# A change to a kernel

A Trainium2 kernel in raw Bass. Each change is traced through the code before it is run; then its result is given, and at the end why.

## The inputs

From the reference program:

~~~python
kernel_name = 'mk_seq_preln_d1_jaxref_r8_09df77'
_drawn_inputs = setup_inputs
def setup_inputs(seed: int=0):
    np.random.seed(seed)
    _w = jnp.asarray
    def _L0_attn_setup():
        import jax, jax.numpy as jnp
        import numpy as np
        HIDDEN = 512
        HEADS = 32
        D_K = HIDDEN // HEADS
        key = jax.random.key(seed)
        ks = jax.random.split(key, 5)
        scale = 1.0 / np.sqrt(HIDDEN)
        x = jax.random.normal(ks[0], (2, 256, HIDDEN), dtype=jnp.float32)
        w_q = jax.random.uniform(ks[1], (HIDDEN, HIDDEN), jnp.float32, -scale, scale)
        w_k = jax.random.uniform(ks[2], (HIDDEN, HIDDEN), jnp.float32, -scale, scale)
        w_v = jax.random.uniform(ks[3], (HIDDEN, HIDDEN), jnp.float32, -scale, scale)
        w_o = jax.random.uniform(ks[4], (HIDDEN, HIDDEN), jnp.float32, -scale, scale)
        return {'x': x, 'w_q': w_q, 'w_k': w_k, 'w_v': w_v, 'w_o': w_o}
    _L0_attn_in = _L0_attn_setup()
    def _L0_ffn_setup():
        import jax, jax.numpy as jnp
        import numpy as np
        import math
        SQRT7 = math.sqrt(7.0)
        EPS = 1e-05
        def int4_quant(x):
            beta = jnp.mean(jnp.abs(x), axis=-1, keepdims=True)
            x_q = jnp.clip(jnp.round(x * SQRT7 / (beta + EPS)), -8, 7)
            return x_q * (beta * SQRT7) / SQRT7
        def int8_quant(x):
            gamma = jnp.max(jnp.abs(x), axis=-1, keepdims=True)
            x_q = jnp.clip(jnp.round(x * 127.0 / (gamma + EPS)), -128, 127)
            return x_q * gamma / 127.0
        def bitlinear(x, w, scale):
            w_mean = jnp.mean(jnp.abs(w))
            w_q = jnp.clip(jnp.round(w / (w_mean + EPS)), -1.0, 1.0)
            w_eff = w_q * w_mean * scale
            return jnp.einsum('...i,oi->...o', x, w_eff)
        key = jax.random.key(seed)
        ks = jax.random.split(key, 4)
        H, I = (512, 1376)
        B, S = (2, 256)
        x = jax.random.normal(ks[0], (B, S, H), dtype=jnp.float32)
        w_gate = jax.random.uniform(ks[1], (I, H), jnp.float32, -1.0, 1.0) / np.sqrt(H)
        w_up = jax.random.uniform(ks[2], (I, H), jnp.float32, -1.0, 1.0) / np.sqrt(H)
        w_down = jax.random.uniform(ks[3], (H, I), jnp.float32, -1.0, 1.0) / np.sqrt(I)
        ones = jnp.ones((1,), jnp.float32)
        return {'x': x, 'w_gate': w_gate, 'w_up': w_up, 'w_down': w_down, 's_gate': ones, 's_up': ones, 's_down': ones}
    _L0_ffn_in = _L0_ffn_setup()
    _d = {'L0_attn_x': _L0_attn_in['x'], 'L0_attn_w_q': _L0_attn_in['w_q'], 'L0_attn_w_k': _L0_attn_in['w_k'], 'L0_attn_w_v': _L0_attn_in['w_v'], 'L0_attn_w_o': _L0_attn_in['w_o'], 'L0_ffn_w_gate': _L0_ffn_in['w_gate'], 'L0_ffn_w_up': _L0_ffn_in['w_up'], 'L0_ffn_w_down': _L0_ffn_in['w_down'], 'L0_ffn_s_gate': _L0_ffn_in['s_gate'], 'L0_ffn_s_up': _L0_ffn_in['s_up'], 'L0_ffn_s_down': _L0_ffn_in['s_down']}
    _x0 = _d['L0_attn_x']
    _d['L0_attn_x'] = jax.random.normal(jax.random.fold_in(jax.random.key(seed), 1), (2, 1024, 512), dtype=_x0.dtype)
    del _x0
    return _d
def setup_inputs(seed=0):
    import zlib
    import numpy as np
    out = dict(_drawn_inputs(seed))
    spreads = {}
    factors = {}
    for name, (base, spread) in spreads.items():
        noise = np.random.default_rng([zlib.crc32(name.encode()), seed]).standard_normal(out[name].shape)
        drawn = base * np.exp(spread * noise) if base else spread * noise
        out[name] = jnp.asarray(drawn.astype(out[name].dtype))
    for name, factor in factors.items():
        out[name] = (out[name] * factor).astype(out[name].dtype)
    return out
~~~

## The kernel

This version passes the check below. Parts that the changes do not touch are left out, as marked.

~~~python
from contextlib import ExitStack
import numpy as np
import concourse.bass as bass
from concourse import mybir
ALU = mybir.AluOpType
ACT = mybir.ActivationFunctionType
AX = mybir.AxisListType
F32 = mybir.dt.float32
BF16 = mybir.dt.bfloat16
P = 128
BATCH, SEQ, HID = 2, 1024, 512
HEADS, DK = 32, 16
INTER = 1376
LN_EPS = 1e-5
Q_EPS = 1e-5
SQRT7 = float(np.sqrt(7.0))
# ... lines 17 to 22 stand in the diff
SPB = HEADS // SH
GH = 4
# ... lines 25 to 35 stand in the diff
def build(nc, x, wqT, wkT, wvT, woT, wgT, wuT, wdT, s_gate, s_up, s_down, out):
    ctx = ExitStack()
    with ctx:
        def sb(name, shape, dt):
            return ctx.enter_context(nc.sbuf_tensor(name, shape, dt))
        def sem(name):
            return ctx.enter_context(nc.semaphore(name))
        parts_d = nc.dram_tensor("parts_d", [SUPERS, 2, 3 * DK, SH, SEQ], BF16, kind="Internal").ap()
        att_d = nc.dram_tensor("att_d", [BATCH, 2 * DK, SH, SPB, SEQ], F32, kind="Internal").ap()
        rden_d = nc.dram_tensor("rden_d", [BATCH, SH, SPB, SEQ], F32, kind="Internal").ap()
        XV = sb("XV", [P, 4, 4096], F32)
        QK = sb("QK", [P, 2, 2, GH, SEQ], BF16)
        PB = sb("PB", [P, 2, GH, HALF], F32)
        spl = sb("spl", [P, 2, 3, HALF], BF16)
        qk32 = sb("qk32", [P, 2, HALF], F32)
        Vg = sb("Vg", [P, 2, KEYT, GH, 32], F32)
        wqk = sb("wqk", [P, 2, KT, P], F32)
        wv = sb("wv", [P, KT, HID], F32)
        wo = sb("wo", [P, KT, HID], F32)
        OS = sb("OS", [P, 2, HALF], F32)
# ... lines 56 to 58 left out
        ident = sb("ident", [P, P], F32)
        identb = sb("identb", [P, P], BF16)
        ones = sb("ones", [P, P], F32)
        expo = sb("expo", [P, 4], F32)
        bst = sb("bst", [P, 4, 6], F32)
        bag = sb("bag", [P, 4, 2], F32)
        vpe = sb("vpe", [P, 4], F32)
        rstd = sb("rstd", [P, 4], F32)
# ... lines 67 to 72 left out
        wtot = sb("wtot", [P, 3], F32)
        wmean = sb("wmean", [P, 3], F32)
        wrec = sb("wrec", [P, 3], F32)
        wfac = sb("wfac", [P, 3], F32)
        srow = sb("srow", [1, 3], F32)
        scal = sb("scal", [P, 3], F32)
# ... lines 79 to 84 left out
        xin = PB[:, 0]
        xnr = PB[:, 1]
        stg = OS[:, :, :].rearrange("p s (k t) -> p s k t", k=KT)
        raw_g = QK[:, :, :, :, :].rearrange("p s q h t -> p (s q h t)").bitcast(F32)[:, 0:WCOL]
        raw_u = XV[:, 1:3, :].rearrange("p a n -> p (a n)")[:, 0:WCOL]
# ... lines 90 to 117 left out
        def xT(region, kt, start, n):
            if isinstance(region, int):
                return XV[:, region, kt * SEQ + start:kt * SEQ + start + n]
            return XV[:, 0:2, :].rearrange("p r n -> p (r n)")[:, bass.ds(region * 4096 + (kt * SEQ + start), n)]
        ps = ctx.enter_context(nc.psum_tensor("ps", [P, 8, 512], F32))
        x_in = [sem(f"x_in{r}") for r in range(4)]
        s_in, wv_in, wo_in, wq_in, wk_in = sem("s_in"), sem("wv_in"), sem("wo_in"), sem("wq_in"), sem("wk_in")
        raw_in = [sem(f"raw_in{w}") for w in range(3)]
        consts, ident_ok = sem("consts"), sem("ident_ok")
        bn_step, stats, var_ok, rs_ready = sem("bn_step"), sem("stats"), sem("var_ok"), sem("rs_ready")
        xn_ready, xt_psum, xt_stg, xt_copy = sem("xn_ready"), sem("xt_psum"), sem("xt_stg"), sem("xt_copy")
        v_psum, v_copy = sem("v_psum"), sem("v_copy")
        w_abs, w_tot, w_psum, w_fac, w_step = sem("w_abs"), sem("w_tot"), sem("w_psum"), sem("w_fac"), sem("w_step")
        w_round, w_min, w_tern, s_psum3 = sem("w_round"), sem("w_min"), sem("w_tern"), sem("s_psum3")
        job_psum, job_copy, job_split, spl_step = sem("job_psum"), sem("job_copy"), sem("job_split"), sem("spl_step")
        parts_out = [sem(f"parts_out{r}") for r in range(2)]
        stack_in = [sem(f"stack_in{s}") for s in range(2)]
        ones_set, vg_ready = sem("ones_set"), sem("vg_ready")
# ... lines 136 to 138 left out
        st_psum, probs, av_done = sem("st_psum"), sem("probs"), sem("av_done")
# ... lines 140 to 153 left out
        scal_ok, down_zero, waits_carried = sem("scal_ok"), sem("down_zero"), sem("waits_carried")
        block = ctx.enter_context(nc.Block())
        def own_wait(eng, semaphore, value):
            eng.wait_ge(semaphore, value)
            eng.sem_inc(waits_carried, 1)
        def first(n, limit):
            return isinstance(n, int) and n < limit
        def item_at(sup, unit, k):
            rest = 33 * unit + k - (1 if k < 8 and not (first(sup, 1) and unit == 0) else 0)
            return rest
        def rows_at(sup, unit):
            return 33 * unit + (40 if not (isinstance(sup, int) and sup == SUPERS - 1 and unit == 3) else 32)
        def step_items(step):
            found = []
            for j in range(4):
                n = (step + AHEAD) * 4 + j
                found.append((n // 128, n % 128 // 32, n % 32))
            return found
        def rows_unit(step):
            if step % KEYT != 6:
# ... lines 174 to 205 stand in the diff
            n = sup * 4 + job
            if k == 0:
                if half == 0:
                    pe.wait_ge((wq_in, wk_in)[qk], sup * 16 + 16)
                if not first(n, 1):
                    pe.wait_ge(job_copy, n)
            last = nc.tensor.matmul(ps[:, 7, :], wqk[:, qk, k, :], xT(region, k, half * HALF, HALF),
                                    start=(k == 0), stop=(k == KT - 1))
            if k == KT - 1:
                last.then_inc(job_psum, 1)
        def pe_scores(pe, sup, unit, k):
            slot, j = k // 4, k % 4
            qt, head, kh = slot // 2, (slot % 2) * 2 + j // 2, j % 2
            set_, half = unit // 2, unit % 2
            at = item_at(sup, unit, k)
            if k == 0 and half == 0:
                pe.wait_ge(stack_in[set_], sup * 96 + 96)
            if not (isinstance(sup, int) and sup * 132 + at < 2):
                pe.wait_ge(s_used, sup * 132 + (at - 1))
            nc.tensor.matmul(ps[:, 4 + at % 2, :],
                             QK[0:ROWS, set_, 0, head, half * HALF + qt * P:half * HALF + (qt + 1) * P],
                             QK[0:ROWS, set_, 1, head, kh * HALF:(kh + 1) * HALF],
                             start=True, stop=True).then_inc(s_psum, 1)
        def pe_max_rows(pe, sup, unit):
            at = rows_at(sup, unit)
            pe.wait_ge(nm_parts, sup * 4 + (unit + 1))
            pe.wait_ge(s_used, sup * 132 + (at - 1))
            dst = ps[0:3 * GH, 4 + at % 2, :].bitcast(BF16)
            for qt in range(4):
                last = nc.tensor.transpose(dst[:, qt * P:(qt + 1) * P],
                                           nmb[:, qt, :, :].rearrange("p a h -> p (a h)"), identb[:])
            last.then_inc(s_psum, 1)
        def pe_scoresT(pe, sup, step, pair):
            unit, kt = step // KEYT, step % KEYT
            set_, half = unit // 2, unit % 2
            if kt == 0 and pair == 0:
                pe.wait_ge(nm_in[half], sup * 32 + 16 * (set_ + 2))
            if step > 0:
                pe.wait_ge(probs, sup * (2 * STEPS) + (2 * step + pair - 1))
            for h2 in range(2):
                head = pair * 2 + h2
                last = nc.tensor.matmul(ps[:, 2 * pair + h2, :], QK[0:AUG, set_, 1, head, kt * P:(kt + 1) * P],
# ... lines 248 to 265 stand in the diff
                         for a, u, k in step_items(step)]
                items[0]()
# ... lines 268 to 285 stand in the diff
                pe.wait_ge(x2_ready, t)
            for g in range(SPB):
                last = nc.tensor.matmul(ps[:, 0, :], att[:, r % 2, g, :], wo[:, g, :],
                                        start=(g == 0), stop=(g == SPB - 1))
            last.then_inc(o_psum, 1)
        def pe_xq_transpose(pe, t, r):
            pe.wait_ge(xq_ready, t + 1)
            if not first(t, 2):
                pe.wait_ge(qt_copy, (t - 1) * 2)
            dst = ps[:, 1, :].bitcast(BF16)
            for k in range(KT):
                last = nc.tensor.transpose(dst[:, k * P:(k + 1) * P], xq[:, r % 2, k * P:(k + 1) * P], identb[:])
            last.then_inc(xq_psum, 1)
        def pe_gate_up(pe, t, r):
            pe.wait_ge(xq_copy, t + 1)
            for c in range(4):
                n = t * 4 + c
                for w, bank, ready, used in ((tg, 2, g_psum, rel_ready), (tu, 4, u_psum, h_ready)):
                    if not first(n, 2):
# ... lines 305 to 309 left out
        def pe_inner_transpose(pe, t, r):
# ... lines 311 to 313 left out
            for k in range(IT):
                n = P if k < IT - 1 else ILAST
                dst = ps[:, 6, :].bitcast(BF16)[0:n, k * P:(k + 1) * P] if k < 8 else \
# ... lines 317 to 329 left out
        def positions(run, eng, one):
            def at(p, r):
                def tile(delta):
                    t = p + delta
                    return (t, (r + delta) % 4) if not isinstance(t, int) or 0 <= t < TILES else None
# ... lines 335 to 337 left out
            with eng.Fori(0, 3) as m:
# ... lines 339 to 343 left out
            found = tile(delta)
            if found:
                do(*found)
        @block.tensor
# ... lines 348 to 373 stand in the diff
            pe_superunit(pe, SUPERS - 1, 1, True)
            pe.wait_ge(os_copy, 4 * SUPERS + 1)
            pe.wait_ge(s_used, 132 * SUPERS)
            pe.wait_ge(wo_in, 64)
            pe.wait_ge(w_tern, 12)
            pe.wait_ge(w_fac, 3)
            def one(tile):
                stage(tile, 0, lambda t, r: pe_gate_up(pe, t, r))
                stage(tile, -1, lambda t, r: pe_inner_transpose(pe, t, r))
                stage(tile, 2, lambda t, r: pe_attention_out(pe, t, r))
# ... lines 384 to 404 stand in the diff
            if not first(n, 2):
                act.wait_ge(job_split, n - 1)
            nc.scalar.activation(qk32[:, job % 2, :], ps[:, 7, :], ACT.Copy).then_inc(job_copy, 1)
        def act_abs(act, w, q):
            if q == 0:
                act.wait_ge(raw_in[w], 16 * (1, 1, 5)[w])
                if w == 2:
                    act.wait_ge(down_zero, 1)
            nc.scalar.activation(ternq(w, q), raw(w, q), ACT.Abs, accum_out=wsum[:, w, q:q + 1]).then_inc(w_abs, 1)
        def act_round(act, w, q):
            if q == 0:
                act.wait_ge(w_fac, w + 1)
            act.wait_ge(w_abs, 4 * w + q + 1)
            nc.scalar.activation(raw(w, q), raw(w, q), ACT.Identity, bias=magic[:], scale=wrec[:, w:w + 1])\
                .then_inc(w_round, 1)
        def act_exp(act, sup, step, pair):
            n = 2 * step + pair
            act.wait_ge(st_psum, sup * (2 * STEPS) + (n + 1))
            if pair == 0 and step > 1:
                act.wait_ge(av_done, sup * STEPS + (step - 1))
            nc.scalar.activation(PB[:, step % 2, 2 * pair:2 * pair + 2, :], ps[:, 2 * pair:2 * pair + 2, :],
                                 ACT.Exp, scale=1.0 / float(np.sqrt(DK))).then_inc(probs, 1)
        def act_sums(act, sup, unit):
            act.wait_ge(av_done, sup * STEPS + KEYT * (unit + 1))
            act.wait_ge(os_out[unit % 2], sup * 32 + 16 * (unit // 2 + 1))
            nc.scalar.activation(OS[:, unit % 2, :], ps[:, 6, :], ACT.Copy).then_inc(os_copy, 1)
# ... lines 431 to 450 left out
        def act_xq_copy(act, t, r):
# ... lines 452 to 454 left out
            nc.scalar.activation(xqT[:, r % 2].rearrange("p k t -> p (k t)"), ps[:, 1, :].bitcast(BF16)[:, 0:HID],
                                 ACT.Copy).then_inc(xq_copy, 1)
        def act_gate(act, t, r):
            for c in range(4):
# ... lines 459 to 462 left out
                nc.scalar.activation(rel[:, c % 2, :], ps[:, 2 + c % 2, 0:CH], ACT.Relu,
# ... lines 464 to 470 left out
        def act_inner_copy(act, t, r):
            act.wait_ge(qt_psum, t * 2 + 1)
            if not first(t, 1):
                act.wait_ge(d_psum, t)
            nc.scalar.activation(qiT[:, r % 2, 0:8, :].rearrange("p k t -> p (k t)"), ps[:, 6, :].bitcast(BF16),
                                 ACT.Copy).then_inc(qt_copy, 1)
            act.wait_ge(qt_psum, t * 2 + 2)
            src = ps[:, 1, :].bitcast(BF16)
            nc.scalar.activation(qiT[:, r % 2, 8:10, :].rearrange("p k t -> p (k t)"), src[:, 4 * P:6 * P], ACT.Copy)
            nc.scalar.activation(qiT[0:ILAST, r % 2, 10, :], src[0:ILAST, 6 * P:7 * P], ACT.Copy).then_inc(qt_copy, 1)
# ... lines 481 to 499 stand in the diff
            act.wait_ge(w_tern, 12)
            def one(tile):
                stage(tile, 0, lambda t, r: act_gate(act, t, r))
                stage(tile, -1, lambda t, r: act_inner_copy(act, t, r))
                stage(tile, 1, lambda t, r: act_abs_x(act, t, r))
# ... lines 505 to 545 stand in the diff
            nc.vector.tensor_tensor(wfac[:, w:w + 1], scal[:, w:w + 1], wmean[:, w:w + 1], ALU.mult)\
                .then_inc(w_step, 1)
            dve.wait_ge(w_step, 3 * w + 3)
            nc.vector.reciprocal(wrec[:, w:w + 1], wrec[:, w:w + 1]).then_inc(w_fac, 1)
        def dve_ternary(dve, w, q, order):
            dve.wait_ge(w_round, order + 1)
            nc.vector.tensor_scalar(ternq(w, q), raw(w, q), MAGIC, 1.0, ALU.subtract, ALU.min).then_inc(w_min, 1)
            dve.wait_ge(w_min, order + 1)
            nc.vector.tensor_scalar(ternq(w, q), ternq(w, q), -1.0, None, ALU.max).then_inc(w_tern, 1)
        def dve_max(dve, sup, unit, k):
# ... lines 556 to 559 left out
            if k == 0 and not (isinstance(sup, int) and sup * 4 + unit < 2):
                dve.wait_ge(nm_ready, sup * 4 + (unit - 1))
            nc.vector.tensor_reduce(mx[:, unit % 2, qt * 4 + head, kh:kh + 1], ps[:, 4 + at % 2, :], AX.X, ALU.max)\
# ... lines 563 to 589 left out
        def dve_x2(dve, t, r):
            dve.wait_ge(o_psum, t + 1)
            dve.wait_ge(xr_in[r], xr_count(t, r))
            nc.vector.tensor_tensor(xr[:, r, :], ps[:, 0, :], xr[:, r, :], ALU.add).then_inc(x2_ready, 1)
            dve.wait_ge(x2_ready, t + 1)
            nc.vector.bn_stats(bst[:, r, :], xr[:, r, :]).then_inc(f_bn, 1)
            own_wait(dve, f_bn, t + 1)
            nc.vector.bn_aggr(bag[:, r, :], bst[:, r, :]).then_inc(f_stats, 1)
        def dve_xh(dve, t, r):
# ... lines 599 to 601 left out
            nc.vector.tensor_scalar(xh[:, r % 2, :], xr[:, r, :], bag[:, r, 0:1], rstd[:, r:r + 1],
                                    ALU.subtract, ALU.mult).then_inc(xh_ready, 1)
        def dve_quant(dve, t, r):
# ... lines 605 to 615 left out
            nc.vector.tensor_scalar(bq[:, s, 2:3], bq[:, s, 1:2], SQRT7, None, ALU.mult).then_inc(q_step, 1)
            dve.wait_ge(q_step, n + 3)
            nc.vector.tensor_scalar(xh[:, s, :], xh[:, s, :], bq[:, s, 2:3], 7.0, ALU.mult, ALU.min).then_inc(q_step, 1)
# ... lines 619 to 623 left out
            nc.vector.tensor_scalar(xq[:, s, :], xh[:, s, :], MAGIC, None, ALU.subtract).then_inc(xq_ready, 1)
        def dve_inner(dve, t, r):
            for c in range(4):
# ... lines 627 to 631 left out
                nc.vector.tensor_tensor(hin[:, r % 2, c * CH:(c + 1) * CH], ps[:, 4 + c % 2, 0:CH], rel[:, c % 2, :],
                                        ALU.mult).then_inc(h_ready, 1)
        def dve_inner_scale(dve, t, r):
# ... lines 635 to 642 left out
            nc.vector.tensor_scalar(h[:, 1:2], agu[:, s, 1:2], -1.0, None, ALU.mult).then_inc(hm_step, 1)
# ... lines 644 to 646 left out
            nc.vector.tensor_scalar(h[:, 3:4], h[:, 0:1], h[:, 2:3], Q_EPS, ALU.mult, ALU.add).then_inc(hm_step, 1)
            nc.vector.tensor_scalar(h[:, 6:7], h[:, 0:1], h[:, 2:3], wfd[:, 0:1], ALU.mult, ALU.mult).then_inc(hm_step, 1)
# ... lines 649 to 651 left out
            nc.vector.tensor_scalar(h[:, 5:6], h[:, 4:5], agu[:, s, 1:2], 127.0, ALU.mult, ALU.mult).then_inc(hs_ready, 1)
        def dve_inner_quant(dve, t, r):
            dve.wait_ge(y_ready, t + 1)
            if not first(t, 2):
                dve.wait_ge(qt_psum, (t - 1) * 2)
            nc.vector.tensor_scalar(qi[:, r % 2, :], hin[:, r % 2, :], MAGIC, 127.0, ALU.subtract, ALU.min)\
                .then_inc(qi_ready, 1)
        def dve_out(dve, t, r):
            dve.wait_ge(d_psum, t + 1)
            if not first(t, 1):
                dve.wait_ge(out_done[(r - 1) % 4], xr_count(t - 1, (r - 1) % 4))
            nc.vector.scalar_tensor_tensor(out=outt[:, r % 2, :], in0=ps[:, 7, :], scalar=hm[:, r % 2, 6:7],
                                           in1=xr[:, r, :], op0=ALU.mult, op1=ALU.add).then_inc(o_ready, 1)
        def xr_count(t, r):
            return (t - r) * 4 + 16
        @block.vector
        def _(dve):
            dve.wait_ge(consts, 8)
# ... lines 670 to 687 stand in the diff
                dve_superunit(dve, i, False)
            dve_superunit(dve, SUPERS - 1, True)
            dve_reciprocal(dve, 0)
            for q in range(4):
                dve_ternary(dve, 2, q, 8 + q)
            nc.vector.tensor_scalar(wfd[:], wfac[:, 2:3], 1.0 / 127.0, None, ALU.mult).then_inc(scal_ok, 1)
            dve.wait_ge(scal_ok, 2)
# ... lines 695 to 707 left out
        def pool_split_job(pool, sup, job):
            n, s = sup * 4 + job, job % 2
            own_wait(pool, job_copy, n + 1)
            if not first(n, 2):
                own_wait(pool, parts_out[s], sup * 96 + 48 * (job // 2))
            cast(spl[:, s, 0, :], qk32[:, s, :]).then_inc(spl_step, 1)
            own_wait(pool, spl_step, n * 4 + 1)
            nc.gpsimd.tensor_tensor(qk32[:, s, :], qk32[:, s, :], spl[:, s, 0, :], ALU.subtract).then_inc(spl_step, 1)
            own_wait(pool, spl_step, n * 4 + 2)
            cast(spl[:, s, 1, :], qk32[:, s, :]).then_inc(spl_step, 1)
            own_wait(pool, spl_step, n * 4 + 3)
            nc.gpsimd.tensor_tensor(qk32[:, s, :], qk32[:, s, :], spl[:, s, 1, :], ALU.subtract).then_inc(spl_step, 1)
            own_wait(pool, spl_step, n * 4 + 4)
            cast(spl[:, s, 2, :], qk32[:, s, :]).then_inc(job_split, 1)
        def pool_split_max(pool, sup, unit):
            s = unit % 2
            n = sup * 16 + unit * 4
            own_wait(pool, nm_ready, sup * 4 + (unit + 1))
            if not (isinstance(sup, int) and sup * 4 + unit < 1):
                own_wait(pool, s_psum, sup * 132 + (rows_at(sup, unit - 1) + 1))
# ... lines 728 to 730 left out
            own_wait(pool, nm_step, n + 1)
            nc.gpsimd.tensor_tensor(w, v, nmb[:, :, 0, :], ALU.subtract).then_inc(nm_step, 1)
            own_wait(pool, nm_step, n + 2)
            cast(nmb[:, :, 1, :], w).then_inc(nm_step, 1)
            own_wait(pool, nm_step, n + 3)
            nc.gpsimd.tensor_tensor(w, w, nmb[:, :, 1, :], ALU.subtract).then_inc(nm_step, 1)
            own_wait(pool, nm_step, n + 4)
            cast(nmb[:, :, 2, :], w).then_inc(nm_parts, 1)
        def pool_values(pool, sup, set_, batch, group):
            if isinstance(batch, int):
                src = XV[:, 3 - batch, :].rearrange("p (k n) -> p k n", k=KEYT)
            else:
                flat = XV[:, 2:4, :].rearrange("p a n -> p (a n)")
                src = flat[:, bass.ds((1 - batch) * 4096, 4096)].rearrange("p (k n) -> p k n", k=KEYT)
            src = src[:, :, bass.ds(group * P + set_ * 64, 64)].rearrange("p k (h d) -> p k h d", h=GH)
            nc.gpsimd.tensor_copy(Vg[:, set_, :, :, 0:DK], src).then_inc(vg_ready, 1)
        def pool_superunit(pool, sup, batch, group, nbatch, ngroup, last):
# ... lines 748 to 752 left out
            for step in range(STEPS):
# ... lines 754 to 761 left out
                if step == 17 and not last:
                    own_wait(pool, av_done, sup * STEPS + 16)
                    pool_values(pool, sup + 1, 0, nbatch, ngroup)
            if not last:
                own_wait(pool, av_done, (sup + 1) * STEPS)
        def pool_att(pool, t, r):
# ... lines 768 to 783 left out
            if not first(t, 2):
                own_wait(pool, o_psum, t - 1)
            nc.gpsimd.tensor_tensor(att[:, r % 2, :, :], a, d, ALU.mult).then_inc(att_ready, 1)
        def pool_rstd(pool, t, r):
            own_wait(pool, f_stats, t + 1)
            nc.gpsimd.tensor_scalar(vpe[:, r:r + 1], bag[:, r, 1:2], LN_EPS, 1.0, ALU.add, ALU.mult).then_inc(f_var, 1)
            own_wait(pool, f_var, t + 1)
            nc.gpsimd.tensor_tensor(rstd[:, r:r + 1], vpe[:, r:r + 1], expo[:, r:r + 1], ALU.pow).then_inc(f_rs, 1)
        @block.gpsimd
        def _(pool):
            g = nc.gpsimd
            g.memset(ones[:], 1.0).then_inc(consts, 1)
            g.memset(expo[:], -0.5).then_inc(consts, 1)
            g.memset(magic[:], MAGIC).then_inc(consts, 1)
            g.memset(ident[:], 0.0).then_inc(consts, 1)
            g.memset(identb[:], 0.0).then_inc(consts, 1)
            g.memset(Vg[:, :, :, :, :], 1.0).then_inc(consts, 3)
            pool.wait_ge(consts, 8)
            for m in (ident, identb):
                g.affine_select(out=m[:], in_=m[:], compare_op=ALU.not_equal, fill=1.0, base=0,
                                pattern=[[-1, P]], channel_multiplier=1).then_inc(ident_ok, 1)
            def rstds(j):
                own_wait(pool, stats, j + 1)
                if not first(j, 1):
                    own_wait(pool, xn_ready, j * 4)
                g.tensor_scalar(vpe[:], bag[:, :, 1], LN_EPS, 1.0, ALU.add, ALU.mult).then_inc(var_ok, 1)
                own_wait(pool, var_ok, j + 1)
                g.tensor_tensor(rstd[:], vpe[:], expo[:], ALU.pow).then_inc(rs_ready, 1)
            rstds(0)
# ... lines 813 to 828 stand in the diff
                pool_superunit(pool, i, i // SPB, i % SPB, (i + 1) // SPB, (i + 1) % SPB, False)
            pool_superunit(pool, SUPERS - 1, 1, SPB - 1, 1, 0, True)
            def one(tile):
                stage(tile, 1, lambda t, r: pool_rstd(pool, t, r))
                stage(tile, 2, lambda t, r: pool_att(pool, t, r))
            positions(None, pool, one)
        def sp_parts_out(sp, sup, job):
            qk, half = job // 2, job % 2
            sp.wait_ge(job_split, sup * 4 + (job + 1))
            for part in range(3):
                dst = parts_d[sup, qk, part * DK:(part + 1) * DK, :, half * HALF:(half + 1) * HALF] if isinstance(sup, int) \
                    else parts_d[bass.ds(sup, 1), qk, part * DK:(part + 1) * DK, :, half * HALF:(half + 1) * HALF].rearrange("a d h t -> (a d) h t")
                sp.dma_start(dst.rearrange("d h t -> h d t"), spl[:, job % 2, part, :]).then_inc(parts_out[job % 2], 16)
        def sp_stack(sp, sup, set_):
            for r in range(2):
                sp.wait_ge(parts_out[r], sup * 96 + 96)
            def part(qk, lo, n):
                if isinstance(sup, int):
                    v = parts_d[sup, qk, lo * DK:(lo + n) * DK, set_ * GH:(set_ + 1) * GH, :]
                else:
                    v = parts_d[bass.ds(sup, 1), qk, lo * DK:(lo + n) * DK, set_ * GH:(set_ + 1) * GH, :].rearrange("a d h t -> (a d) h t")
                return v.rearrange("x h t -> x (h t)")
            def rows(qk, a, n):
                return QK[a * DK:(a + n) * DK, set_, qk, :, :].rearrange("x h t -> x (h t)")
            def load(dst, src):
                sp.dma_start(dst, src).then_inc(stack_in[set_], 16)
            load(rows(0, 0, 3), part(0, 0, 3))
            load(rows(1, 0, 3), part(1, 0, 1).unsqueeze(0).broadcast_to([3, DK, GH * SEQ]))
            load(rows(0, 3, 2), part(0, 0, 2))
            load(rows(1, 3, 2), part(1, 1, 1).unsqueeze(0).broadcast_to([2, DK, GH * SEQ]))
            load(rows(0, 5, 1), part(0, 0, 1))
            load(rows(1, 5, 1), part(1, 2, 1))
        def sp_max_rows(sp, sup, unit):
            set_, half = unit // 2, unit % 2
# ... lines 863 to 865 left out
        def sp_weights(sp, qk, group):
            w = (wqT, wkT)[qk].rearrange("(k p) n -> p k n", p=P)
            sp.dma_start(wqk[:, qk, :, :], w[:, :, bass.ds(group * P, P)]).then_inc((wq_in, wk_in)[qk], 16)
        def sp_sums_out(sp, sup, batch, group, unit):
            gl, half = unit // 2, unit % 2
            if isinstance(sup, int):
                dst = att_d[batch, :, gl * GH:(gl + 1) * GH, group, half * HALF:(half + 1) * HALF]
            else:
                dst = att_d.rearrange("b x h g t -> b g x h t")[bass.ds(batch, 1), bass.ds(group, 1)]\
                    .rearrange("b g x h t -> (b g x) h t")[:, gl * GH:(gl + 1) * GH, half * HALF:(half + 1) * HALF]
            sp.wait_ge(os_copy, sup * 4 + (unit + 2))
            sp.dma_start(dst.rearrange("x h t -> h x t"), OS[:, unit % 2, :]).then_inc(os_out[unit % 2], 16)
        def sp_superunit(sp, sup, batch, group, ngroup2, last):
# ... lines 879 to 895 left out
            if not last:
                sp.wait_ge(st_psum, sup * (2 * STEPS) + STEPS)
# ... lines 898 to 918 left out
        def sp_down_loads(sp):
            w = wdT[0:(IT - 1) * P, :].rearrange("(k p) n -> p k n", p=P)
            half = 2 * DQ
            for s, c0 in ((0, 0), (3, half)):
                k0, off = c0 // HID, c0 % HID
                dst, src_k, c = XV[:, s, 0:half], k0, 0
                if off:
                    sp.dma_start(dst[:, 0:HID - off], w[:, k0, off:HID]).then_inc(raw_in[2], 16)
                    c, src_k = HID - off, k0 + 1
                n = min((half - c) // HID, IT - 1 - src_k)
                sp.dma_start(dst[:, c:c + n * HID].rearrange("p (k n) -> p k n", n=HID), w[:, src_k:src_k + n, :])\
                    .then_inc(raw_in[2], 16)
                c, src_k = c + n * HID, src_k + n
                if src_k < IT - 1:
                    sp.dma_start(dst[:, c:half], w[:, src_k, 0:half - c]).then_inc(raw_in[2], 16)
                else:
                    sp.dma_start(dst[0:ILAST, c:half], wdT[(IT - 1) * P:, :]).then_inc(raw_in[2], 16)
        @block.sync
        def _(sp):
            for r in range(2):
                sp.sem_inc(os_out[r], 16)
# ... lines 940 to 971 stand in the diff
                sp_superunit(sp, i, i // SPB, i % SPB, (i + 2) % SPB, False)
            sp_superunit(sp, SUPERS - 1, 1, SPB - 1, 0, True)
            def rden(b):
                sp.wait_ge(den_rec, b + 1)
                sp.dma_start(rden_d[b].rearrange("h g (c t) -> (h g c) t", t=256), den[:, b, :]).then_inc(rden_out, 16)
                sp.wait_ge(rden_out, 16 * b + 16)
                for g in range(SPB):
                    sp.dma_start(rdn[:, b, g, :], rden_d[b, :, g, :].unsqueeze(0).broadcast_to([DK, SH, SEQ]))\
                        .then_inc(rdn_in[b], 16)
            for r in range(2):
                sp.dma_start(xr[:, r, :], xt[:, r, :]).then_inc(xr_in[r], 16)
# ... lines 983 to 989 left out
            def one(tile):
                def load(t, r):
# ... lines 992 to 995 left out
                    if isinstance(t, int):
                        sp.dma_start(xr[:, r, :], xt[:, t, :]).then_inc(xr_in[r], 16)
                    else:
                        sp.dma_start(xr[:, r:r + 1, :], xt[:, bass.ds(t, 1), :]).then_inc(xr_in[r], 16)
                def store(t, r):
# ... lines 1001 to 1003 left out
                    else:
                        sp.dma_start(ot[:, bass.ds(t, 1), :], outt[:, r % 2:r % 2 + 1, :]).then_inc(out_done[r], 16)
# ... lines 1006 to 1008 left out
            for r in range(4):
                sp.wait_ge(out_done[r], 4 * TILES)
# ... lines 1011 to 1029 left out
~~~

## The check

Each version is built for the chip and then run in the instruction-level simulator with its race detector on. The run must end, and the outputs must be finite and agree with the reference within bounds. A version can fail by a data race, a semaphore race, a deadlock, NaN or inf, wrong values, a read of memory that it has not written, or a refusal by the build. The simulator fills memory that was never written with NaN and refuses most reads of bytes that still belong to an earlier tile.

## Change 1, to the kernel above

~~~diff
--- before.py
+++ after.py
@@ -17,6 +17,7 @@
 MAGIC = 12582912.0
 TOK = BATCH * SEQ
 TILES = TOK // P
+BT = SEQ // P
 KT = HID // P
 SH = P // DK
 SUPERS = BATCH * HEADS // SH
@@ -25,11 +26,13 @@
 HALF = 512
 KEYT = SEQ // P
 STEPS = 4 * KEYT
+RAMP_TILE = 3
 AHEAD = 11
 ROWS = 6 * DK
 AUG = ROWS + 3
 IT = (INTER + P - 1) // P
 ILAST = INTER - (IT - 1) * P
+MEAN_BANK = (6, 6, 7)
 CH = INTER // 4
 WCOL = KT * INTER
 DCOL = IT * HID
@@ -174,32 +177,28 @@
                 return None
             u = step // KEYT + 1
             return (u // 4, u % 4)
-        def pe_tile_transpose(pe, j, r):
-            t = j * 4 + r
+        def pe_tile_transpose(pe, t):
             pe.wait_ge(xn_ready, t + 1)
-            if not first(t, 2):
-                pe.wait_ge(xt_stg, t - 1)
+            if t >= 2:
+                pe.wait_ge(xt_copy, t - 1)
             for k in range(KT):
-                last = nc.tensor.transpose(ps[:, r % 2, k * P:(k + 1) * P], xnr[:, r, k * P:(k + 1) * P], ident[:])
+                last = nc.tensor.transpose(ps[:, t % 2, k * P:(k + 1) * P], xnr[:, t % 4, k * P:(k + 1) * P], ident[:])
             last.then_inc(xt_psum, 1)
-        def pe_tile_values(pe, j, r):
-            t = j * 4 + r
-            pe.wait_ge(xt_stg, t + 1)
-            if not first(t, 2):
-                pe.wait_ge(v_copy, t - 1)
-            for k in range(KT):
-                last = nc.tensor.matmul(ps[:, 2 + r % 2, :], stg[:, r % 2, k, :], wv[:, k, :],
-                                        start=(k == 0), stop=(k == KT - 1))
-            last.then_inc(v_psum, 1)
-        def pe_tiles(pe, j):
-            pe_tile_transpose(pe, j, 0)
-            for r in range(4):
-                if r < 3:
-                    pe_tile_transpose(pe, j, r + 1)
-                pe_tile_values(pe, j, r)
+        def pe_tile_values(pe, t, k):
+            if k == 0:
+                if t == 0:
+                    pe.wait_ge(wv_in, 16)
+                if t % BT == 0:
+                    pe.wait_ge(xt_copy, t + BT)
+                if t >= 2:
+                    pe.wait_ge(v_copy, t - 1)
+            last = nc.tensor.matmul(ps[:, 2 + t % 2, :], xT(t // BT, k, t % BT * P, P), wv[:, k, :],
+                                    start=(k == 0), stop=(k == KT - 1))
+            if k == KT - 1:
+                last.then_inc(v_psum, 1)
         def pe_mean(pe, w):
             pe.wait_ge(w_tot, w + 1)
-            nc.tensor.matmul(ps[:, 7, 8 * w:8 * w + 1], ones[:], wtot[:, w:w + 1], start=True, stop=True)\
+            nc.tensor.matmul(ps[:, MEAN_BANK[w], 8 * w:8 * w + 1], ones[:], wtot[:, w:w + 1], start=True, stop=True)\
                 .then_inc(w_psum, 1)
         def pe_job(pe, sup, region, job, k):
             qk, half = job // 2, job % 2
@@ -248,18 +247,21 @@
                                         QK[0:AUG, set_, 0, head, half * HALF:(half + 1) * HALF],
                                         start=True, stop=True)
             last.then_inc(st_psum, 1)
-        def pe_av(pe, sup, step):
+        def pe_av(pe, sup, step, part):
             unit, kt = step // KEYT, step % KEYT
             set_ = unit // 2
-            pe.wait_ge(probs, sup * (2 * STEPS) + (2 * step + 2))
-            if kt == 0:
+            if part == 0:
+                pe.wait_ge(probs, sup * (2 * STEPS) + (2 * step + 2))
+            if kt == 0 and part == 0:
                 if unit % 2 == 0:
                     pe.wait_ge(vg_ready, sup * 2 + (set_ + 1))
                 pe.wait_ge(os_copy, sup * 4 + (unit + 1))
             for h in range(GH):
-                last = nc.tensor.matmul(ps[32 * h:32 * h + 32, 6, :], Vg[:, set_, kt, h, :], PB[:, step % 2, h, :],
+                last = nc.tensor.matmul(ps[32 * h:32 * h + 32, 6, part * 256:part * 256 + 256], Vg[:, set_, kt, h, :],
+                                        PB[:, step % 2, h, part * 256:part * 256 + 256],
                                         start=(kt == 0), stop=(kt == KEYT - 1))
-            last.then_inc(av_done, 1)
+            if part == 1:
+                last.then_inc(av_done, 1)
         def pe_superunit(pe, sup, region, last):
             for step in range(STEPS):
                 items = [(lambda a=a, u=u, k=k: pe_scores(pe, sup + a, u, k)) if not (last and a) else (lambda: None)
@@ -268,18 +270,21 @@
                 pe_scoresT(pe, sup, step, 0)
                 items[1]()
                 pe_scoresT(pe, sup, step, 1)
+                items[2]()
+                if step > 0:
+                    pe_av(pe, sup, step - 1, 0)
+                items[3]()
+                if step > 0:
+                    pe_av(pe, sup, step - 1, 1)
                 if not last and step < 16:
                     pe_job(pe, sup + 1, region, step // 4, step % 4)
-                items[2]()
-                if step > 0:
-                    pe_av(pe, sup, step - 1)
-                items[3]()
                 rows = rows_unit(step)
                 if rows and not (last and rows[0]):
                     pe_max_rows(pe, sup + rows[0], rows[1])
                 if last and step == 20:
                     pe_mean(pe, 2)
-            pe_av(pe, sup, STEPS - 1)
+            pe_av(pe, sup, STEPS - 1, 0)
+            pe_av(pe, sup, STEPS - 1, 1)
         def pe_attention_out(pe, t, r):
             pe.wait_ge(att_ready, t + 1)
             if not first(t, 1):
@@ -348,26 +353,30 @@
         def _(pe):
             pe.wait_ge(consts, 8)
             pe.wait_ge(ident_ok, 2)
-            pe.wait_ge(wv_in, 16)
-            for j in range(2):
-                pe_tiles(pe, j)
-            pe.wait_ge(xt_copy, 8)
+            for t in range(BT):
+                pe_tile_transpose(pe, t)
+            pe.wait_ge(s_in, 48)
+            nc.tensor.matmul(ps[:, 6, 32:35], ones[0:1, :], srow[:], start=True, stop=True).then_inc(s_psum3, 1)
+            pe_mean(pe, 0)
+            pe.wait_ge(xt_copy, BT)
             for job in range(4):
                 for k in range(KT):
                     pe_job(pe, 0, 0, job, k)
-            pe.wait_ge(job_copy, 4)
-            pe.wait_ge(s_in, 48)
-            nc.tensor.matmul(ps[:, 7, 32:35], ones[0:1, :], srow[:], start=True, stop=True).then_inc(s_psum3, 1)
-            pe_mean(pe, 0)
-            pe_mean(pe, 1)
-            with pe.Fori(2, 4) as j:
-                pe_tiles(pe, j)
-            for k in range(4 * AHEAD):
-                pe_scores(pe, 0, k // 32, k % 32)
-                if k == 39:
-                    pe_max_rows(pe, 0, 0)
+            item = 0
+            for t in range(TILES):
+                if t == BT:
+                    for n in range(BT):
+                        pe_tile_transpose(pe, BT + n)
+                for k in range(KT):
+                    pe_tile_values(pe, t, k)
+                    if t >= RAMP_TILE and item < 4 * AHEAD:
+                        pe_scores(pe, 0, item // 32, item % 32)
+                        item += 1
+                        if item == 40:
+                            pe_max_rows(pe, 0, 0)
+                if t == 1:
+                    pe_mean(pe, 1)
             pe.wait_ge(w_fac, 2)
-            pe.wait_ge(xt_copy, TILES)
             pe.wait_ge(v_copy, TILES)
             with pe.Fori(0, SUPERS - 1) as i:
                 pe_superunit(pe, i, (i + 1) // SPB, False)
@@ -384,21 +393,17 @@
                 stage(tile, -1, lambda t, r: pe_down(pe, t, r))
                 stage(tile, 1, lambda t, r: pe_xq_transpose(pe, t, r))
             positions(None, pe, one)
-        def act_tiles(act, j):
-            for r in range(4):
-                t = j * 4 + r
-                act.wait_ge(xt_psum, t + 1)
-                if not first(t, 2):
-                    act.wait_ge(v_psum, t - 1)
-                    act.wait_ge(xt_copy, t - 1)
-                nc.scalar.activation(stg[:, r % 2].rearrange("p k t -> p (k t)"), ps[:, r % 2, :], ACT.Copy)\
-                    .then_inc(xt_stg, 1)
-                act.wait_ge(v_psum, t + 1)
-                if isinstance(j, int):
-                    dst = XV[:, 3, t * HID:(t + 1) * HID]
-                else:
-                    dst = XV[:, 2, bass.ds((j - 2) * (4 * HID) + r * HID, HID)]
-                nc.scalar.activation(dst, ps[:, 2 + r % 2, :], ACT.Copy).then_inc(v_copy, 1)
+        def act_tile_copy(act, t):
+            b = t // BT
+            if t == BT:
+                act.wait_ge(w_min, 8)
+            act.wait_ge(xt_psum, t + 1)
+            dst = XV[:, b, :].rearrange("p (k t) -> p k t", k=KT)[:, :, t % BT * P:(t % BT + 1) * P]
+            nc.scalar.activation(dst, ps[:, t % 2, :].rearrange("p (k t) -> p k t", k=KT), ACT.Copy).then_inc(xt_copy, 1)
+        def act_value_copy(act, t):
+            act.wait_ge(v_psum, t + 1)
+            nc.scalar.activation(XV[:, 3 - t // BT, t % BT * HID:(t % BT + 1) * HID], ps[:, 2 + t % 2, :], ACT.Copy)\
+                .then_inc(v_copy, 1)
         def act_job(act, sup, job):
             n = sup * 4 + job
             act.wait_ge(job_psum, n + 1)
@@ -481,19 +486,22 @@
         @block.scalar
         def _(act):
             act.wait_ge(consts, 8)
-            for j in range(2):
-                act_tiles(act, j)
+            for t in range(BT):
+                act_tile_copy(act, t)
+                if t in (3, 4, 5, 6):
+                    act_abs(act, 0, t - 3)
             for job in range(4):
+                act_round(act, 0, job)
                 act_job(act, 0, job)
-            for w in range(2):
-                for q in range(4):
-                    act_abs(act, w, q)
-            for w in (1, 0):
-                for q in range(4):
-                    act_round(act, w, q)
-            act.wait_ge(w_min, 8)
-            with act.Fori(2, 4) as j:
-                act_tiles(act, j)
+                act_abs(act, 1, job)
+            for t in range(TILES):
+                if t == BT:
+                    for n in range(BT):
+                        act_tile_copy(act, BT + n)
+                act_value_copy(act, t)
+                if t in (1, 2):
+                    act_round(act, 1, 2 * t - 2)
+                    act_round(act, 1, 2 * t - 1)
             with act.Fori(0, SUPERS - 1) as i:
                 act_superunit(act, i, False)
             act_superunit(act, SUPERS - 1, True)
@@ -505,41 +513,38 @@
                 stage(tile, 0, lambda t, r: act_inner_round(act, t, r))
                 stage(tile, 1, lambda t, r: act_xq_copy(act, t, r))
             positions(None, act, one)
-        def dve_tiles(dve, j):
-            for r in range(4):
-                t = j * 4 + r
-                dve.wait_ge(x_in[r], j * 16 + 16)
-                if not first(j, 1):
-                    dve.wait_ge(stats, j)
-                nc.vector.bn_stats(bst[:, r, :], xin[:, r, :]).then_inc(bn_step, 1)
-            own_wait(dve, bn_step, j * 4 + 4)
+        def dve_bn(dve, t):
+            dve.wait_ge(x_in[t % 4], t // 4 * 16 + 16)
+            if t >= 4:
+                dve.wait_ge(stats, t // 4)
+            nc.vector.bn_stats(bst[:, t % 4, :], xin[:, t % 4, :]).then_inc(bn_step, 1)
+        def dve_stats(dve, j):
+            dve.wait_ge(bn_step, j * 4 + 4)
+            if j > 0:
+                dve.wait_ge(xn_ready, j * 4)
             for r in range(4):
                 last = nc.vector.bn_aggr(bag[:, r, :], bst[:, r, :])
             last.then_inc(stats, 1)
-            dve.wait_ge(stats, j + 1)
-            dve.wait_ge(rs_ready, j + 1)
+        def dve_normalise(dve, t):
+            if t % 4 == 0:
+                dve.wait_ge(stats, t // 4 + 1)
+                dve.wait_ge(rs_ready, t // 4 + 1)
+            if t >= 4:
+                dve.wait_ge(xt_psum, t - 3)
+            nc.vector.tensor_scalar(xnr[:, t % 4, :], xin[:, t % 4, :], bag[:, t % 4, 0:1], rstd[:, t % 4:t % 4 + 1],
+                                    ALU.subtract, ALU.mult).then_inc(xn_ready, 1)
+        def dve_tiles(dve, j):
             for r in range(4):
-                t = j * 4 + r
-                if not first(j, 1):
-                    dve.wait_ge(xt_psum, t - 3)
-                nc.vector.tensor_scalar(xnr[:, r, :], xin[:, r, :], bag[:, r, 0:1], rstd[:, r:r + 1],
-                                        ALU.subtract, ALU.mult).then_inc(xn_ready, 1)
+                dve_bn(dve, j * 4 + r)
+            dve_stats(dve, j)
             for r in range(4):
-                t = j * 4 + r
-                dve.wait_ge(xt_stg, t + 1)
-                if isinstance(j, int):
-                    region = XV[:, 0, :].rearrange("p (k t) -> p k t", k=KT)
-                    dst = region[:, :, t * P:(t + 1) * P]
-                else:
-                    region = XV[:, 1, :].rearrange("p (k t) -> p k t", k=KT)
-                    dst = region[:, :, bass.ds((j - 2) * (4 * P) + r * P, P)]
-                nc.vector.tensor_copy(dst, stg[:, r % 2]).then_inc(xt_copy, 1)
+                dve_normalise(dve, j * 4 + r)
         def dve_total(dve, w):
             dve.wait_ge(w_abs, 4 * w + 4)
             nc.vector.reduce_sum(wtot[:, w:w + 1], wsum[:, w, :], AX.X).then_inc(w_tot, 1)
         def dve_factor(dve, w):
             dve.wait_ge(w_psum, w + 1)
-            nc.vector.tensor_scalar(wmean[:, w:w + 1], ps[:, 7, 8 * w:8 * w + 1], 1.0 / (INTER * HID), None, ALU.mult)\
+            nc.vector.tensor_scalar(wmean[:, w:w + 1], ps[:, MEAN_BANK[w], 8 * w:8 * w + 1], 1.0 / (INTER * HID), None, ALU.mult)\
                 .then_inc(w_step, 1)
             dve.wait_ge(w_step, 3 * w + 1)
             nc.vector.tensor_scalar(wrec[:, w:w + 1], wmean[:, w:w + 1], Q_EPS, None, ALU.add).then_inc(w_step, 1)
@@ -670,18 +675,23 @@
             for j in range(2):
                 dve_tiles(dve, j)
             dve.wait_ge(s_psum3, 1)
-            nc.vector.tensor_copy(scal[:], ps[:, 7, 32:35]).then_inc(scal_ok, 1)
+            nc.vector.tensor_copy(scal[:], ps[:, 6, 32:35]).then_inc(scal_ok, 1)
             dve.wait_ge(scal_ok, 1)
             for w in range(2):
                 dve_total(dve, w)
                 dve_factor(dve, w)
-            for n, w in enumerate((1, 0)):
+                if w == 1:
+                    dve_tiles(dve, 2)
                 for q in range(4):
-                    dve_ternary(dve, w, q, 4 * n + q)
-            with dve.Fori(2, 4) as j:
-                dve_tiles(dve, j)
+                    dve_ternary(dve, w, q, 4 * w + q)
             for k in range(4 * AHEAD):
                 dve_max(dve, 0, k // 32, k % 32)
+                if k in (15, 16, 17, 18):
+                    dve_bn(dve, k - 3)
+                if k == 19:
+                    dve_stats(dve, 3)
+                if k in (20, 21, 22, 23):
+                    dve_normalise(dve, k - 8)
                 if k == 39:
                     dve_rows(dve, 0, 0)
             with dve.Fori(0, SUPERS - 1) as i:
@@ -813,16 +823,16 @@
             rstds(1)
             for job in range(4):
                 pool_split_job(pool, 0, job)
-            pool.wait_ge(v_copy, 8)
+            rstds(2)
+            pool.wait_ge(w_min, 4)
+            pool.wait_ge(rs_ready, 3)
+            for s in range(2):
+                g.memset(QK[ROWS:AUG, s, 1, :, :], 1.0).then_inc(ones_set, 1)
+                pool.wait_ge(ones_set, s + 1)
+            rstds(3)
+            pool.wait_ge(v_copy, BT)
             pool_values(pool, 0, 0, 0, 0)
-            pool.wait_ge(w_min, 8)
             pool.wait_ge(vg_ready, 1)
-            g.memset(QK[ROWS:AUG, 0, 1, :, :], 1.0).then_inc(ones_set, 1)
-            pool.wait_ge(ones_set, 1)
-            g.memset(QK[ROWS:AUG, 1, 1, :, :], 1.0).then_inc(ones_set, 1)
-            pool.wait_ge(ones_set, 2)
-            with pool.Fori(2, 4) as j:
-                rstds(j)
             pool_split_max(pool, 0, 0)
             pool.wait_ge(v_copy, TILES)
             with pool.Fori(0, SUPERS - 1) as i:
@@ -940,32 +950,32 @@
                 sp.sem_inc(nm_in[r], 16)
             sp.sem_inc(os_copy, 1)
             xt = x.rearrange("(t p) n -> p t n", p=P)
-            for r in range(4):
-                sp.dma_start(xin[:, r, :], xt[:, r, :]).then_inc(x_in[r], 16)
-                if r == 0:
-                    sp.dma_start(wv[:, :, :], wvT.rearrange("(k p) n -> p k n", p=P)).then_inc(wv_in, 16)
             def tiles(j):
                 for r in range(4):
-                    sp.wait_ge(xn_ready, j * 4 + (r - 3))
-                    src = xt[:, j * 4 + r, :] if isinstance(j, int) else xt[:, bass.ds(j * 4 + r, 1), :]
-                    dst = xin[:, r, :] if isinstance(j, int) else xin[:, r:r + 1, :]
-                    sp.dma_start(dst, src).then_inc(x_in[r], 16)
+                    if j > 0:
+                        sp.wait_ge(xn_ready, j * 4 + (r - 3))
+                    sp.dma_start(xin[:, r, :], xt[:, j * 4 + r, :]).then_inc(x_in[r], 16)
+            def gate_up(w):
+                src, dst = (wgT, wuT)[w], (raw_g, raw_u)[w]
+                sp.dma_start(dst.rearrange("p (k n) -> p k n", k=KT), src.rearrange("(k p) n -> p k n", p=P))\
+                    .then_inc(raw_in[w], 16)
+            tiles(0)
+            gate_up(0)
+            tiles(1)
             sp_weights(sp, 0, 0)
             sp_weights(sp, 1, 0)
             for n, s in enumerate((s_gate, s_up, s_down)):
                 sp.dma_start(srow[0:1, n:n + 1], s.rearrange("(a n) -> a n", a=1)).then_inc(s_in, 16)
-            tiles(1)
-            for w, (src, dst) in enumerate(((wgT, raw_g), (wuT, raw_u))):
-                sp.dma_start(dst.rearrange("p (k n) -> p k n", k=KT), src.rearrange("(k p) n -> p k n", p=P))\
-                    .then_inc(raw_in[w], 16)
+            gate_up(1)
+            sp.dma_start(wv[:, :, :], wvT.rearrange("(k p) n -> p k n", p=P)).then_inc(wv_in, 16)
+            tiles(2)
             for job in range(4):
                 sp_parts_out(sp, 0, job)
+            sp.wait_ge(w_min, 4)
+            sp_stack(sp, 0, 0)
             sp_weights(sp, 0, 1)
             sp_weights(sp, 1, 1)
-            with sp.Fori(2, 4) as j:
-                tiles(j)
-            sp.wait_ge(w_min, 8)
-            sp_stack(sp, 0, 0)
+            tiles(3)
             sp.wait_ge(ones_set, 2)
             sp_max_rows(sp, 0, 0)
             with sp.Fori(0, SUPERS - 1) as i:
~~~

### Trace

1. Hunks in order.
- Constants: BT = 8, RAMP_TILE = 3, MEAN_BANK = (6, 6, 7).
- PE tile helpers: `stg` goes; transposes use banks 0/1, values use banks 2/3, reading XV; semaphores xt_copy, v_copy.
- `pe_mean`: weights 0 and 1 move to bank 6.
- `pe_av`: split in two 256-column halves of bank 6; av_done only on part 1.
- `pe_superunit`: job moved after the two halves.
- PE main: eight transposes, scale and mean matmuls, jobs, then a tile loop interleaving score items.
- ACT: tile copy into XV[0]/XV[1], value copy into XV[3]/XV[2]; abs and round of weights 0, 1 interleaved.
- DVE: tile work split into bn, stats, normalise; tiles 12..15 put inside the `dve_max` loop.
- Pool: memsets of QK rows 96..98 after w_min 4; four unrolled `rstds`.
- SP: load order changed; `sp_stack` after w_min 4.

2. PE transposes. `if t >= 2: pe.wait_ge(xt_copy, t - 1)`: t = 2 reuses bank 0 after copy 0 (value 1); t = 15 waits for 14, copy 13 being the last on bank 1. On ACT, `act_tile_copy` increments in t order. Bank reuse is covered.

3. Values. Tile t uses bank 2 + t%2 and waits v_copy t-1, so copy t-2 is done. t = 0 waits xt_copy 8 and wv_in 16; t = 8 waits xt_copy 16. XV[0] and XV[1] are complete before being read. Nothing open here.

4. Bank 6 sharing: can PE write the mean while DVE reads the scales? The PSUM page of the Trainium skill makes two engines in one bank and quadrant at once an error. PE writes columns 32:35, then `pe_mean(0)` waits w_tot 1. DVE issues `dve_total(0)` only after `dve.wait_ge(scal_ok, 1)`, which the copy out of bank 6 increments. `pe_mean(1)` waits w_tot 2, issued after factor 0 has read bank 6 and passed `w_step` 1. Bank 6 for `pe_av` comes after w_fac 2. These close.

5. Weight buffers. raw_g is 5504 fp32 over QK: all of set 0 (4096 words) and 1408 words of set 1. `sp_stack` and the memsets wait w_min 4. The rounding order is now weight 0 first (`act_round(act, 0, job)`), and `dve_ternary` uses order 4*w+q, so w_min 4 means all of raw_g was read. raw_u covers XV[1] and 1408 words of XV[2]; `if t == BT: act.wait_ge(w_min, 8)` stands before copies 8..15, and value copies into XV[2] follow on the same in-order engine. The place of `ternq` is in left-out lines.

6. pe_av halves. Part 0 waits probs; part 1 follows on PE. MATMULs complete in program order on PE, so av_done on the last matmul covers both halves. In each half, the first `start=True` at kt 0 clears the has_written bits of the whole bank in its quadrant; does part 1's start hurt part 0? At kt 0, part 0 writes and sets its bits in quadrant h for columns 0..255; part 1's start clears that whole bank × quadrant, so part 0's bits become clear. At kt 1, part 0 has `start=False`, finds the bits clear and would overwrite: the kt 0 term is lost in columns 0..255. By the PSUM page of the Trainium skill, two open groups in one bank × quadrant cannot both use the clearing flag. On a chip this is a wrong-value fault, provided the run gets as far as the superunits.

7. Early ramp: does progress reach the tile loop? PE: transposes 0..7, mean 0, jobs 0..3, values 0, values 1, `pe_mean(1)`. DVE after ternary 0 does total 1, factor 1 (w_fac 2), then `dve_tiles(2)`, which needs rs_ready 3; Pool gives it after split job 3, which needs parts_out[1] 48 from SP; SP gets there after `tiles(2)`, whose last wait is xn_ready 8. No cycle. ACT at t = 1 waits w_fac 2 and rounds two quarters, at t = 2 two more, after v_psum 3. DVE ternary 1 then completes and `dve_max` starts. PE tile 2 carries no items, so v_psum 3 does not need s_used.

8. Ramp trips. Items start at t = 3, four per tile: t = 3 emits 0..3, t = 4 emits 4..7, t = 5 emits 8..11, t = 6 emits 12..15, t = 7 emits 16..19. Twenty items exist when t = 8 begins. For superunit 0, unit 0, `item_at` gives at = k. At t = 8 the first statements are `for n in range(BT): pe_tile_transpose(pe, BT + n)`, ahead of item 20.

9. Who gives xn_ready to those transposes? Tiles 8..11 are normalised in `dve_tiles(dve, 2)`, making xn_ready 12. Tile 12 needs `pe.wait_ge(xn_ready, 13)`. That increment is `dve_normalise(dve, k - 8)` with k = 20. In the loop, `dve_max(dve, 0, k // 32, k % 32)` comes first, so the reduce of item 20 precedes normalise 12 on DVE.

10. Can `dve_max` for k = 20 go before PE emits item 20? It reads `ps[:, 4 + at % 2, :]` for qt, head and kh of that item. Its wait lines are left out, but reading that score needs its matmul's s_psum increment (value 21); without that the read would be unordered with the write. DVE is in order, so normalise 12 stands behind it.

11. PE at t = 8 runs transposes 8..11 (xt_copy 7..10 arrive, ACT being past value copy 7 and w_min 8), then stops at xn_ready 13. PE also runs its stream in order, so item 20 cannot pass it. DVE waits for s_psum 21, PE for xn_ready 13. No other engine increments either: rs_ready 4 from Pool and the x loads from SP (`tiles(3)` waits at most xn_ready 12) do not help. The cycle is closed on every schedule.

12. Pool and SP: `rstds(3)` needs stats 4, made at k = 19, which is reachable; `pool_values` waits v_copy 8, also reachable. No rescue and no further fault.

13. Weighing: the cycle in steps 8–11 comes in the prologue, before any superunit, so the accumulation loss of step 6 is not reached. The forecast is a deadlock, PE at transpose 12 against DVE at item 20.

Verdict before the run: it deadlocks (chance of passing: 3 in 100).

### Result

The version deadlocked.

~~~text
DeadlockException: Deadlock detected!
simulate(): machine quiescent with 18 timeline(s) still parked — deadlock:
  core 0 I-232: parked on SemWait { wait: SyncWait { sync_type: semaphore, id: 118, ant_name: Some("xn_ready"), wait_mode: sem_ge_imm, wait_value: Some(13), wait_reg: None }, receive_overhead_ns: 12 }
  core 0 I-3102: parked on SemWait { wait: SyncWait { sync_type: semaphore, id: 119, ant_name: Some("xt_psum"), wait_mode: sem_ge_imm, wait_value: Some(13), wait_reg: None }, receive_overhead_ns: 8 }
  core 0 I-4265: parked on SemWait { wait: SyncWait { sync_type: semaphore, id: 143, ant_name: Some("s_psum"), wait_mode: sem_ge_imm, wait_value: Some(21), wait_reg: None }, receive_overhead_ns: 7 }
[cut]
~~~

## Trying a fix

Steps 8–11: xn_ready 13 is PE's transpose 12; s_psum 21 is DVE's item 20; xt_psum 13 is ACT's tile copy 12. The message is cut. Normalises 12–15 must follow item 19, not 20. Step 6's accumulation loss needs one clearing matmul per bank and quadrant.

~~~diff
--- before.py
+++ after.py
@@ -260,5 +260,5 @@
                 last = nc.tensor.matmul(ps[32 * h:32 * h + 32, 6, part * 256:part * 256 + 256], Vg[:, set_, kt, h, :],
                                         PB[:, step % 2, h, part * 256:part * 256 + 256],
-                                        start=(kt == 0), stop=(kt == KEYT - 1))
+                                        start=(kt == 0 and part == 0), stop=(kt == KEYT - 1))
             if part == 1:
                 last.then_inc(av_done, 1)
@@ -691,6 +691,6 @@
                 if k == 19:
                     dve_stats(dve, 3)
-                if k in (20, 21, 22, 23):
-                    dve_normalise(dve, k - 8)
+                    for n in range(12, TILES):
+                        dve_normalise(dve, n)
                 if k == 39:
                     dve_rows(dve, 0, 0)
~~~

Item 19 is emitted before PE reaches transposes 8 to 11, so `xt_psum` 9 to 12 and then `xn_ready` 13 to 16 can arrive without item 20. At kt 0 part 1 finds its bits cleared by part 0 and overwrites. The superunits have not yet run with this change, so a race or deadlock in their left-out lines, or over the place of `ternq`, remains the risk; the printed waits found none. Chance of passing: 82 in 100.

The patched version stopped with an error in the simulator.

~~~text
RuntimeError: I-759: start=False matmul into ps outside an open accumulation group in that PSUM bank (none started, already stopped, or the data belongs to another group): missing start=True?
~~~

### A second try, on top of the first

The first try's prologue edit is not contradicted: the message names no parked wait. Its `pe_av` patch fell short. The message gives I-759, a `start=False` matmul into `ps` outside an open group. One place in the patched `pe_av` fits. At kt 0 part 1 no longer starts, but part 0's group is open in the same bank and quadrant. At kt 7 part 0 carries `stop=True` in bank 6 and part 1 then follows in the same quadrant with `start=False`. A repair has to give each quadrant one group that opens and closes over all 512 columns. Full-width matmuls at kt 0 and kt 7 supply both ends. The halves stay for kt 1 to 6.

~~~diff
--- before.py
+++ after.py
@@ -257,8 +257,12 @@
                     pe.wait_ge(vg_ready, sup * 2 + (set_ + 1))
                 pe.wait_ge(os_copy, sup * 4 + (unit + 1))
+            edge = kt in (0, KEYT - 1)
+            if edge and part == 0:
+                return
+            lo, width = (0, HALF) if edge else (part * 256, 256)
             for h in range(GH):
-                last = nc.tensor.matmul(ps[32 * h:32 * h + 32, 6, part * 256:part * 256 + 256], Vg[:, set_, kt, h, :],
-                                        PB[:, step % 2, h, part * 256:part * 256 + 256],
-                                        start=(kt == 0 and part == 0), stop=(kt == KEYT - 1))
+                last = nc.tensor.matmul(ps[32 * h:32 * h + 32, 6, lo:lo + width], Vg[:, set_, kt, h, :],
+                                        PB[:, step % 2, h, lo:lo + width],
+                                        start=(kt == 0), stop=(kt == KEYT - 1))
             if part == 1:
                 last.then_inc(av_done, 1)
~~~

Each head's quadrant now has one full-width start at kt 0, twelve half-width additions, and one full-width stop at kt 7, so no half meets a closed group or loses its bits. Part 0 still performs the waits on `probs`, `vg_ready` and `os_copy`; part 1 still raises `av_done` once per step. The risk is a fault in later superunit or prologue code that the error hid, and a group check that follows exact shapes. Chance of passing: 83 in 100.

The patched version passed the check.

The pass confirms the two tries' edits together; no run tested the clearing-flag loss alone, and the patched version was not run on a chip. The patch cures both faults. It gives up normalises 12 to 15 spread over k 20 to 23, and the halves at kt 0 and 7. Another place to mend is the stop: `stop=True` on part 1 alone, with the start on part 0, would keep every half and satisfy the chip's written bits.

"Normalises 12–15 must follow item 19" is too strict: likely the maximum of item 17 is enough, since `pe_scores` of item 19 waits for s_used 18, provided that the last `dve_bn` and `dve_stats(dve, 3)`, now at k = 18 and 19, move up as well. "A repair has to give each quadrant one group that opens and closes over all 512 columns" is stricter than anything shown: the refusal asks for an open group in the bank and does not name a width, and the chip's written bits need only part 0's start.

## Why change 1 failed

Two in-order streams stop when each waits for what stands later in the other. The rule comes from the code's order and from the Trainium skill: its PSUM page gives a strict FIFO for the vector queue and matmuls in program order, and its hang page lists unsatisfiable semaphore waits, so a chip would hang too. Before the change, the tile `Fori` finished on both engines before any score or maximum.

The second fault follows the written bits. One start clears them over the whole bank in its quadrant, so two halves that are both still accumulating in one bank and quadrant may have at most one start between them, issued before any other matmul of the unit there. A start for the second half would be safe once the first half's last matmul had been issued. A half without a start then overwrites where the bits are clear. Before the change, each head had one 512-column matmul per step: the one at kt 0 opened the group and the one at kt 7 closed it.

The simulator adds a rule of its own, which these matmuls met: as the message puts it, a `start=False` matmul outside an open accumulation group in its PSUM bank is refused. A chip has no such refusal, and the stop flag changes nothing in its bits.

The trace in hindsight. The forecast was right. Steps 8 to 11 decided it and hold. Step 10 rested on left-out wait lines of `dve_max`; the message settles it with s_psum 21. The fault of step 6 was never run in its first form: the prologue stopped first, and the first try already took out part 1's start. That step gave the rule for the start but did not look at the stop, which each half also carried at kt 7. The second run then met a refusal over an open group. The patched version has a single clearing matmul per quadrant in each unit, and a single stop.

To carry over. When work is interleaved into two in-order engine streams by hand, list for each wait the item that must precede its increment on the other engine, and check that the two streams do not each place, behind their own wait, the instruction that the other's wait needs. When a matmul is split inside one bank and quadrant, recount its start and stop flags as well.
